# A change to a kernel

A Trainium2 kernel in Tile. Each change is traced through the code before it is run; then its result is given, and at the end why.

## The reference

~~~python
import numpy as np
import jax
import jax.numpy as jnp
def _softmax(x, axis=-1):
    return jax.nn.softmax(x, axis=axis)
def _gelu(x):
    return jax.nn.gelu(x, approximate=True)
def _silu(x):
    return jax.nn.silu(x)
def _sigmoid(x):
    return jax.nn.sigmoid(x)
def _layernorm(x, axis=-1, eps=1e-05):
    m = jnp.mean(x, axis=axis, keepdims=True)
    v = jnp.var(x, axis=axis, keepdims=True)
    return (x - m) / jnp.sqrt(v + eps)
def _scatter_add(tgt, idx, src, axis=0):
    return tgt.at[idx].add(src)
def _segment_sum(src, seg, n):
    return jax.ops.segment_sum(src, seg, n)
kernel_name = 'mk_prb_d1_jaxref_r4_58ec1c'
def setup_inputs(seed: int=0):
    np.random.seed(seed)
    _w = jnp.asarray
    def _L0_attn_setup():
        import jax, jax.numpy as jnp
        import numpy as np
        NUM_HEADS = 16
        D_MODEL = 256
        HEAD_DIM = D_MODEL // NUM_HEADS
        EPS = 1e-06
        def _feature_map(x):
            return jax.nn.elu(x) + 1.0
        key = jax.random.key(seed)
        ks = jax.random.split(key, 9)
        B, S, D = (4, 2048, D_MODEL)
        scale = 1.0 / np.sqrt(D)
        inputs_q = jax.random.normal(ks[0], (B, S, D), dtype=jnp.float32)
        Wq = jax.random.normal(ks[1], (D, D), dtype=jnp.float32) * scale
        Wk = jax.random.normal(ks[2], (D, D), dtype=jnp.float32) * scale
        Wv = jax.random.normal(ks[3], (D, D), dtype=jnp.float32) * scale
        Wo = jax.random.normal(ks[4], (D, D), dtype=jnp.float32) * scale
        bq = jnp.zeros((D,), jnp.float32)
        bk = jnp.zeros((D,), jnp.float32)
        bv = jnp.zeros((D,), jnp.float32)
        bo = jnp.zeros((D,), jnp.float32)
        return {'inputs_q': inputs_q, 'Wq': Wq, 'bq': bq, 'Wk': Wk, 'bk': bk, 'Wv': Wv, 'bv': bv, 'Wo': Wo, 'bo': bo}
    _L0_attn_in = _L0_attn_setup()
    def _L0_ffn_setup():
        import jax, jax.numpy as jnp
        import numpy as np
        MODEL_DIM = 256
        HIDDEN = 512
        NUM_GROUPS = 2
        EXPERTS_PER_GP = 4
        NUM_EXPERTS = NUM_GROUPS * EXPERTS_PER_GP
        TOP_K = 2
        B, T = (2, 512)
        def _swiglu(x):
            a, b = jnp.split(x, 2, axis=-1)
            return jax.nn.silu(a) * b
        key = jax.random.key(seed)
        ks = jax.random.split(key, 7)
        s = 0.02
        return {'x': jax.random.normal(ks[0], (B, T, MODEL_DIM), jnp.float32), 'w_in': jax.random.normal(ks[1], (HIDDEN * 2, MODEL_DIM), jnp.float32) * s, 'w_out': jax.random.normal(ks[2], (MODEL_DIM, HIDDEN), jnp.float32) * s, 'w1': jax.random.normal(ks[3], (HIDDEN * 2, MODEL_DIM), jnp.float32) * s, 'w2': jax.random.normal(ks[4], (NUM_EXPERTS, MODEL_DIM, HIDDEN), jnp.float32) * s, 'wg': jax.random.normal(ks[5], (NUM_GROUPS, MODEL_DIM), jnp.float32) * s, 'we': jax.random.normal(ks[6], (NUM_EXPERTS, MODEL_DIM), jnp.float32) * s, 'gb': jnp.zeros((NUM_GROUPS,), jnp.float32), 'eb': jnp.zeros((NUM_EXPERTS,), jnp.float32)}
    _L0_ffn_in = _L0_ffn_setup()
    _d = {'L0_attn_inputs_q': _L0_attn_in['inputs_q'], 'L0_attn_Wq': _L0_attn_in['Wq'], 'L0_attn_bq': _L0_attn_in['bq'], 'L0_attn_Wk': _L0_attn_in['Wk'], 'L0_attn_bk': _L0_attn_in['bk'], 'L0_attn_Wv': _L0_attn_in['Wv'], 'L0_attn_bv': _L0_attn_in['bv'], 'L0_attn_Wo': _L0_attn_in['Wo'], 'L0_attn_bo': _L0_attn_in['bo'], 'L0_ffn_w_in': _L0_ffn_in['w_in'], 'L0_ffn_w_out': _L0_ffn_in['w_out'], 'L0_ffn_w1': _L0_ffn_in['w1'], 'L0_ffn_w2': _L0_ffn_in['w2'], 'L0_ffn_wg': _L0_ffn_in['wg'], 'L0_ffn_we': _L0_ffn_in['we'], 'L0_ffn_gb': _L0_ffn_in['gb'], 'L0_ffn_eb': _L0_ffn_in['eb']}
    _x0 = _d['L0_attn_inputs_q']
    _d['L0_attn_inputs_q'] = jax.random.normal(jax.random.fold_in(jax.random.key(seed), 1), (16, 512, 256), dtype=_x0.dtype)
    del _x0
    return _d
def reference(L0_attn_inputs_q, L0_attn_Wq, L0_attn_bq, L0_attn_Wk, L0_attn_bk, L0_attn_Wv, L0_attn_bv, L0_attn_Wo, L0_attn_bo, L0_ffn_w_in, L0_ffn_w_out, L0_ffn_w1, L0_ffn_w2, L0_ffn_wg, L0_ffn_we, L0_ffn_gb, L0_ffn_eb):
    def _L0_attn_ref(inputs_q, Wq, bq, Wk, bk, Wv, bv, Wo, bo):
        import jax, jax.numpy as jnp
        import numpy as np
        NUM_HEADS = 16
        D_MODEL = 256
        HEAD_DIM = D_MODEL // NUM_HEADS
        EPS = 1e-06
        def _feature_map(x):
            return jax.nn.elu(x) + 1.0
        B, S, D = inputs_q.shape
        H, Dh = (NUM_HEADS, HEAD_DIM)
        q = (inputs_q @ Wq + bq).reshape(B, S, H, Dh)
        k = (inputs_q @ Wk + bk).reshape(B, S, H, Dh)
        v = (inputs_q @ Wv + bv).reshape(B, S, H, Dh)
        q = _feature_map(q)
        k = _feature_map(k)
        kv = jnp.einsum('bkhd,bkhm->bhdm', k, v)
        out = jnp.einsum('bqhd,bhdm->bqhm', q, kv)
        normalizer = jnp.einsum('bqhd,bkhd->bqh', q, k)
        normalizer = jnp.maximum(normalizer, EPS)
        out = out / normalizer[..., None]
        out = out.reshape(B, S, D)
        return out @ Wo + bo
    def _L0_ffn_ref(x, w_in, w_out, w1, w2, wg, we, gb, eb):
        import jax, jax.numpy as jnp
        import numpy as np
        MODEL_DIM = 256
        HIDDEN = 512
        NUM_GROUPS = 2
        EXPERTS_PER_GP = 4
        NUM_EXPERTS = NUM_GROUPS * EXPERTS_PER_GP
        TOP_K = 2
        B, T = (2, 512)
        def _swiglu(x):
            a, b = jnp.split(x, 2, axis=-1)
            return jax.nn.silu(a) * b
        Bs, Ts, C = x.shape
        S = Bs * Ts
        flat = x.reshape(S, C)
        shared = _swiglu(flat @ w_in.T) @ w_out.T
        g_probs = jax.nn.softmax(flat @ wg.T + gb, axis=-1)
        g_idx = jnp.argmax(g_probs, axis=-1)
        e_logits = flat @ we.T + eb
        egid = jnp.arange(NUM_EXPERTS) // EXPERTS_PER_GP
        masked = jnp.where(g_idx[:, None] == egid[None, :], e_logits, -jnp.inf)
        e_probs = jax.nn.softmax(masked, axis=-1)
        g_prob = jnp.take_along_axis(g_probs, g_idx[:, None], axis=1)
        p_expert = e_probs * g_prob
        topv, topi = jax.lax.top_k(p_expert, TOP_K)
        w_se = jnp.zeros((S, NUM_EXPERTS), x.dtype).at[jnp.arange(S)[:, None], topi].add(topv)
        h = _swiglu(flat @ w1.T)
        routed = jnp.zeros_like(shared)
        for e in range(NUM_EXPERTS):
            routed = routed + h * w_se[:, e:e + 1] @ w2[e].T
        return (shared + routed).reshape(Bs, Ts, C)
    x = L0_attn_inputs_q
    xn = _layernorm(x, axis=-1)
    x = x + _L0_attn_ref(xn, L0_attn_Wq, L0_attn_bq, L0_attn_Wk, L0_attn_bk, L0_attn_Wv, L0_attn_bv, L0_attn_Wo, L0_attn_bo) + _L0_ffn_ref(xn, L0_ffn_w_in, L0_ffn_w_out, L0_ffn_w1, L0_ffn_w2, L0_ffn_wg, L0_ffn_we, L0_ffn_gb, L0_ffn_eb)
    return x
_drawn_inputs = setup_inputs
def setup_inputs(seed=0):
    import zlib
    import numpy as np
    out = dict(_drawn_inputs(seed))
    spreads = {'L0_attn_bq': (0.0, 2.0),
     'L0_attn_bk': (0.0, 2.0),
     'L0_attn_bv': (0.0, 0.8),
     'L0_attn_bo': (0.0, 0.8),
     'L0_ffn_gb': (0.0, 0.8),
     'L0_ffn_eb': (0.0, 0.8)}
    factors = {'L0_attn_Wq': 55.32,
     'L0_attn_Wk': 28.52,
     'L0_ffn_w1': 8.0,
     'L0_ffn_w2': 8.0,
     'L0_ffn_wg': 8.0,
     'L0_ffn_we': 8.0,
     'L0_attn_Wv': 8.0,
     'L0_attn_Wo': 5.575,
     'L0_ffn_w_in': 8.0,
     'L0_ffn_w_out': 8.0}
    for name, (base, spread) in spreads.items():
        noise = np.random.default_rng([zlib.crc32(name.encode()), seed]).standard_normal(out[name].shape)
        drawn = base * np.exp(spread * noise) if base else spread * noise
        out[name] = jnp.asarray(drawn.astype(out[name].dtype))
    for name, factor in factors.items():
        out[name] = (out[name] * factor).astype(out[name].dtype)
    return out
~~~

## The kernel

This version passes the check below. Parts that the changes do not touch are left out, as marked.

~~~python
import itertools
from contextlib import ExitStack, nullcontext
import concourse.bass as bass
import concourse.tile as tile
from concourse import mybir
from concourse._compat import with_exitstack
from concourse.bass import ts
from concourse.masks import make_identity
FP = mybir.dt.float32
AF = mybir.ActivationFunctionType
ALU = mybir.AluOpType
AX = mybir.AxisListType
P = 128
LN_EPS = 1e-5
ATT_EPS = 1e-6
@with_exitstack
def block_kernel(
    ctx: ExitStack,
    tc: tile.TileContext,
    x: bass.AP,
    wq: bass.AP,
    wk: bass.AP,
    wv: bass.AP,
    wo: bass.AP,
    bq: bass.AP,
    bk: bass.AP,
    bv: bass.AP,
    bo: bass.AP,
    w_in: bass.AP,
    w1: bass.AP,
    w_out: bass.AP,
    w2: bass.AP,
    wg: bass.AP,
    we: bass.AP,
    gb: bass.AP,
    eb: bass.AP,
    out: bass.AP,
):
    nc = tc.nc
    B, S, D = x.shape
    G = wg.shape[1]
    E = we.shape[1]
    EG = E // G
    HID = w_out.shape[0]
    DH = 16
    KD = D // P
    KH = HID // P
    NT = S // P
    assert G == 2 and EG == 4 and D == 256 and S == 512
    PAIRS = [(g * EG + i, g * EG + i + d) for g in range(G) for d in range(1, EG) for i in range(EG - d)]
    NP = len(PAIRS)
    GP = NP // G
    TT = B * NT
    TILES = TT + NP - 1
    LINE = [0, 1, 2, 3, 0, 2, 1, 3]
    SPOT = [0, 1, 2, 4, 6, 3]
    NL = len(LINE)
    BASE = D + 2
    ROW = HID + BASE
    SURE, STEP = 67, 4
    AHEAD = 3
    TR = 5
    LIST = TT * P
    WORDS = 8
    FREE = 2 * LIST
    const = ctx.enter_context(tc.tile_pool(name="const", bufs=1))
    wp = ctx.enter_context(tc.tile_pool(name="weights", bufs=1))
    keep = ctx.enter_context(tc.tile_pool(name="keep", bufs=1))
    work = ctx.enter_context(tc.tile_pool(name="work", bufs=2))
    one = ctx.enter_context(tc.tile_pool(name="one", bufs=1))
    small = ctx.enter_context(tc.tile_pool(name="small", bufs=2))
    dram = ctx.enter_context(tc.tile_pool(name="dram", bufs=1, space=bass.MemoryType.DRAM))
    ps_mm = ctx.enter_context(tc.tile_pool(name="ps_mm", bufs=6, space=bass.MemoryType.PSUM))
    ps_y = ctx.enter_context(tc.tile_pool(name="ps_y", bufs=2, space=bass.MemoryType.PSUM))
    U32 = mybir.dt.uint32
    h_d = dram.tile([TT * P, ROW], FP, name="h_d")
    lists_d = dram.tile([NP * TT + TILES - TT + 1, P * WORDS], U32, name="lists_d")
    xn_d = [dram.tile([S, D], FP, name=f"xn_d_{i}") for i in range(2)]
    q_d = [dram.tile([S, D], FP, name=f"q_d_{i}") for i in range(2)]
    out_rows = out.rearrange("b s d -> (b s) d")
    x_all, kk_all, qq_all, xn_all = (
        keep.tile([P, 2, NT, D], FP, name=f"{n}_all") for n in ("x", "kk", "qq", "xn")
    )
    hs_all = keep.tile([P, KH, S], FP, name="hs_all")
    def load_x(b, pieces=1):
        xt = x_all[:, b % 2]
        n = NT // pieces
        for i in range(pieces):
            tc.keep_in_program_order(nc.sync.dma_start(
                out=xt[:, ts(i, n), :], in_=x[b, ts(i, n * P), :].rearrange("(t p) d -> p t d", p=P)
            ))
        return xt
    Q = 32
    NQ = P // Q
    def by_quadrant(a):
        return a.rearrange("p (q c i) -> p c q i", q=NQ, i=Q)
    eps_sb = const.tile([P, 1], FP)
    nc.gpsimd.memset(eps_sb, LN_EPS)
    ident = const.tile([P, P], FP)
    make_identity(nc, ident)
    xs = {0: load_x(0, NT)}
    KR = D + E + G
    wkr_sb = wp.tile([P, KD, KR], FP)
    w2_sb = wp.tile([P, KH, G * NL * D], FP)
    LATE = G * NL - 4
    def spare(i, n=1):
        first = (LATE + 2 * (i % 2)) * D
        return w2_sb[:, i // 2, first : first + n * HID]
    nc.scalar.dma_start(out=wkr_sb[:, :, D : D + E], in_=we.rearrange("(p c) e -> p c e", p=P))
    nc.scalar.dma_start(out=wkr_sb[:, :, D + E : KR], in_=wg.rearrange("(p c) e -> p c e", p=P))
    nc.scalar.dma_start(out=wkr_sb[:, :, 0:D], in_=wk.rearrange("(p c) f -> p c f", p=P))
    root = const.tile([P, 1], FP)
# ... lines 113 to 115 left out
    bkr_sb = const.tile([P, KR], FP)
# ... lines 117 to 119 left out
    bq_sb = const.tile([P, D], FP)
    nc.gpsimd.dma_start(out=bq_sb, in_=bq.partition_broadcast(P))
    bv_sb = const.tile([P, KD], FP)
# ... lines 123 to 126 left out
    bo_sb = const.tile([P, D], FP)
# ... lines 128 to 130 left out
    SEVEN = 7
    w1_in = [spare(i) for i in range(SEVEN)]
    win_sb = wp.tile([P, SEVEN, HID], FP)
# ... lines 134 to 139 left out
        rows = w.rearrange("(p c) f -> p c f", p=P)
# ... lines 141 to 143 left out
    wv_sb = wp.tile([P, KD, D], FP)
# ... lines 145 to 149 left out
    wo_sb = wp.tile([P, KD, D], FP)
# ... lines 151 to 154 left out
    wout_sb = wp.tile([P, KH, D], FP)
    nc.sync.dma_start(out=wout_sb, in_=w_out.rearrange("(c p) d -> p c d", p=P))
    def load_expert(i):
        W = HID // NQ
        for q in range(NQ):
            tc.keep_in_program_order(nc.sync.dma_start(
                out=w2_sb[ts(q, Q), :, ts(i, D)],
                in_=w2[ts(q, W), i // NL * EG + LINE[i % NL], :].rearrange("(c j) d -> j c d", j=Q),
            ))
    ones = const.tile([P, P], FP)
    nc.gpsimd.memset(ones, 1.0)
    headmask = const.tile([P, P], FP)
# ... lines 167 to 174 left out
    BF = mybir.dt.bfloat16
    ones_bf = const.tile([P, P], BF)
    nc.gpsimd.memset(ones_bf, 1.0)
    before = const.tile([P, P], BF)
# ... lines 179 to 182 left out
    place = const.tile([P, NT * G, EG], FP)
    for j in range(EG):
        nc.gpsimd.memset(place[:, :, j : j + 1], float(j))
    ids = const.tile([P, TT], U32)
    nc.gpsimd.iota(ids, pattern=[[P, TT]], base=0, channel_multiplier=1)
    lists_at = const.tile([P, NP], FP)
    nc.gpsimd.iota(lists_at, pattern=[[LIST, NP]], base=0, channel_multiplier=0,
                   allow_small_or_imprecise_dtypes=True)
    row = const.tile([P, 1], FP)
    nc.gpsimd.iota(row, pattern=[[0, 1]], base=0, channel_multiplier=P,
                   allow_small_or_imprecise_dtypes=True)
    first_slot = const.tile([P, TR], FP)
    nc.gpsimd.iota(first_slot, pattern=[[P, TR]], base=0, channel_multiplier=TR * P,
                   allow_small_or_imprecise_dtypes=True)
    steps = const.tile([P, NP], FP)
# ... lines 198 to 200 left out
    hot = keep.tile([P, TT, NP], BF)
    ahead_of = keep.tile([P, TT + 1, NP], BF)
    nc.gpsimd.memset(ahead_of[:, 0, :], 0.0)
    last_xn, last_copy = [], []
    def turn(to, rows, tag, b, parts):
        blocks = work.tile([P, S // Q, KD * Q], FP, tag="blocks", name=f"{tag}_{b}")
        for q in range(NQ):
            nc.sync.dma_start(
                out=blocks[ts(q, Q)],
                in_=rows[:, ts(q, KD * Q)].rearrange("(n j) m -> j n m", j=Q),
            )
        def place():
            return nc.vector.transpose(
                to.rearrange("p c (n j) -> p n c j", j=Q),
                blocks.rearrange(f"p n {parts} -> p n c i", i=Q),
            )
        return place
    def normalize(b):
        xt = xs[b]
        st = small.tile([P, NT, 6], FP, tag="st", name=f"st_{b}")
        mv = small.tile([P, NT, 2], FP, tag="mv", name=f"mv_{b}")
        sd = small.tile([P, NT], FP, tag="sd", name=f"sd_{b}")
        rs = small.tile([P, NT], FP, tag="rs", name=f"rs_{b}")
# ... lines 224 to 240 left out
        xnT = work.tile([P, KD, S], FP, tag="xnT", name=f"xnT_{b}")
# ... lines 242 to 244 left out
    def first():
        pin = tc.keep_in_program_order
        stats = []
        for b in range(2):
            stats.append([
                small.tile([P, NT, n], FP, tag=tag, name=f"{tag}_{b}")
# ... lines 251 to 253 left out
        lg = small.tile([P, NT, E + G], FP, tag="lg", name="lg_0")
        xnT = [work.tile([P, KD, S], FP, tag="xnT", name=f"xnT_{b}") for b in range(2)]
        pks, pqs = [], []
        def measure(b, t):
            st, mv, _, _ = stats[b]
            pin(nc.vector.bn_stats(out=st[:, t, :], in_=xs[b][:, t, :]))
            pin(nc.vector.bn_aggr(out=mv[:, t, :], in_=st[:, t, :]))
        def scale(b, t, n):
            _, mv, sd, rs = stats[b]
            pin(nc.scalar.activation(sd[:, t : t + n, 0], mv[:, t : t + n, 1], AF.Sqrt, bias=eps_sb))
            pin(nc.vector.reciprocal(rs[:, t : t + n], sd[:, t : t + n]))
            for i in range(t, t + n):
                last_xn[:] = [pin(nc.vector.tensor_scalar(
                    xn_all[:, b, i, :], xs[b][:, i, :], mv[:, i, 0:1], rs[:, i], ALU.subtract, ALU.mult
                ))]
        def place(b, t):
            pt = ps_mm.tile([P, KD, P], FP, tag="mm", name=f"pt_{b}_{t}")
            for c in range(KD):
                pin(nc.tensor.transpose(
                    pt[:, c, :], xn_all[:, b, t, :].rearrange("p (m c) -> p c m", c=KD)[:, c], ident
                ))
            last_copy[:] = [pin(nc.scalar.copy(xnT[b][:, :, ts(t, P)], pt))]
        def times(to, t, w):
            for k in range(KD):
                pin(nc.tensor.matmul(
                    to, lhsT=xnT[0][:, k, ts(t, P)], rhs=w[:, k, :], start=(k == 0), stop=(k == KD - 1)
                ))
        def keys(t):
            pks.append(ps_mm.tile([P, KR], FP, tag="mm", name=f"pk_0_{t}"))
            times(pks[t], t, wkr_sb)
        def queries(t):
            if t % 2 == 0:
                pqs.append(ps_y.tile([P, 2, D], FP, tag="py", name=f"pq_0_{t}"))
            times(pqs[-1][:, t % 2, :], t, wq_sb)
        def keep(t):
            pin(nc.vector.tensor_tensor(kk[:, t, :], pks[t][:, 0:D], bkr_sb[:, 0:D], ALU.add))
            pin(nc.vector.tensor_tensor(lg[:, t, :], pks[t][:, D:KR], bkr_sb[:, D:KR], ALU.add))
# ... lines 291 to 301 left out
        for t in range(2):
            keep(t)
        for t in range(NT):
            measure(1, t)
        for t in range(2, NT):
            keep(t)
        scale(1, 0, NT)
        for t in range(NT):
            place(1, t)
        for i, pq in enumerate(pqs):
            nc.vector.tensor_tensor(
                qq[:, 2 * i : 2 * i + 2, :], pq, bq_sb.unsqueeze(1).to_broadcast([P, 2, D]), ALU.add
            )
        return xnT, (qq, kk, lg)
    def residual(b):
        res = work.tile([P, NT, BASE], FP, tag="res", name=f"res_{b}")
        xt = xs.pop(b)
        for t in range(NT):
            nc.gpsimd.tensor_tensor(res[:, t, 0:D], xt[:, t, :], bo_sb, ALU.add)
        return res
    def feature_map(b, y, tag):
        low = one.tile([P, NT, D], FP, tag="low", name=f"{tag}_{b}")
        if tag == "km":
            nc.vector.tensor_scalar(low, y, 0.0, None, ALU.min)
            nc.scalar.activation(low, low, AF.Exp)
        else:
            nc.scalar.activation(low, y, AF.Relu, scale=-1.0)
            nc.scalar.activation(low, low, AF.Exp, scale=-1.0)
        return nc.vector.scalar_tensor_tensor(y, y, 0.0, low, ALU.max, ALU.add)
    def project(b, xnT):
        kk = kk_all[:, b % 2]
        qq = qq_all[:, b % 2]
        lg = small.tile([P, NT, E + G], FP, tag="lg", name=f"lg_{b}")
        for t in range(NT):
            pk = ps_mm.tile([P, KR], FP, tag="mm", name=f"pk_{b}_{t}")
# ... lines 337 to 344 left out
        for t2 in range(0, NT, 2):
            pq = ps_mm.tile([P, 2, D], FP, tag="mm", name=f"pq_{b}_{t2}")
# ... lines 347 to 357 left out
    def route(b, lg, res):
        def tl(n, tag):
            return small.tile([P, NT, n], FP, tag=tag, name=f"{tag}_{b}")
        def grouped(a):
            return a.rearrange("p t (g e) -> p t g e", g=G)
        def spread(a):
            return a.unsqueeze(3).to_broadcast([P, NT, G, EG])
# ... lines 365 to 385 left out
        nc.vector.tensor_tensor(
            grouped(pe), grouped(ex[:, :, 0:E]), spread(sm[:, :, 0:G]), ALU.mult
        )
        pf = pe.rearrange("p t (g e) -> p (t g) e", g=G)
        wins = small.tile([P, NT * G, EG], FP, tag="wins", name=f"wins_{b}")
        beats = small.tile([P, NT * G, EG - 1], FP, tag="beats", name=f"beats_{b}")
        nc.gpsimd.tensor_copy(wins, place)
        for s in range(1, EG):
            n = EG - s
# ... lines 395 to 399 left out
        sel = small.tile([P, NT * G, EG], FP, tag="sel", name=f"sel_{b}")
        nc.vector.scalar_tensor_tensor(
            sel, wins, EG - 2.5, gm.rearrange("p t g -> p (t g)").unsqueeze(2).to_broadcast([P, NT * G, EG]),
            ALU.is_ge, ALU.mult,
        )
        nc.vector.tensor_tensor(
            pe, pe, sm[:, :, G : G + 1].to_broadcast([P, NT, E]), ALU.mult
        )
        mine = hot[:, ts(b, NT), :]
        marks = mine.rearrange("p t (g c) -> p (t g) c", g=G)
        parts = small.tile([P, 2, NT * G, GP], FP, tag="parts", name=f"parts_{b}")
        c = 0
        for d in range(1, EG):
            n = EG - d
            nc.vector.tensor_tensor(
                marks[:, :, c : c + n], sel[:, :, 0:n], sel[:, :, d:EG], ALU.mult
            )
            i, j = (0, 1) if d < EG - 1 else (1, 0)
            nc.vector.tensor_tensor(
                parts[:, i, :, c : c + n], marks[:, :, c : c + n], pf[:, :, 0:n], ALU.mult
            )
            nc.vector.tensor_tensor(
                parts[:, j, :, c : c + n], marks[:, :, c : c + n], pf[:, :, d:EG], ALU.mult
            )
            c += n
        for i in range(2):
            nc.vector.tensor_reduce(
                res[:, :, D + i : D + i + 1],
                parts[:, i].rearrange("p (t g) c -> p t (g c)", g=G), AX.X, ALU.add,
            )
        for t in range(b * NT, (b + 1) * NT):
            nc.gpsimd.tensor_tensor(ahead_of[:, t + 1, :], ahead_of[:, t, :], hot[:, t, :], ALU.add)
    def clear_lists():
        free = work.tile([P, P * WORDS], U32, tag="blocks", name="free")
        nc.gpsimd.memset(free, FREE)
        R = lists_d.shape[0]
        for r in range(0, R, P):
            n = min(P, R - r)
            nc.sync.dma_start(out=lists_d[r : r + n, :], in_=free[0:n, :])
    entries = lists_d.rearrange("r (w o) -> (r w) o", o=1)
    def enlist(b):
        pr = ps_y.tile([P, NT, NP], FP, tag="py", name=f"pr_{b}")
        flat = pr.rearrange("p t c -> p (t c)")
        mine = hot[:, ts(b, NT), :]
        nc.tensor.matmul(flat, lhsT=before, rhs=mine.rearrange("p t c -> p (t c)"), start=True, stop=False)
        nc.tensor.matmul(
            flat, lhsT=ones_bf, rhs=ahead_of[:, ts(b, NT), :].rearrange("p t c -> p (t c)"),
            start=False, stop=True,
        )
        rk = small.tile([P, NT, NP], FP, tag="rk", name=f"rk_{b}")
        nc.vector.tensor_tensor(rk, pr, lists_at.unsqueeze(1).to_broadcast([P, NT, NP]), ALU.add)
        nc.vector.tensor_tensor(rk, rk, mine, ALU.mult)
        rf = small.tile([P, NT], FP, tag="rf", name=f"rf_{b}")
        nc.vector.tensor_reduce(rf, rk, AX.X, ALU.add)
        spot = small.tile([P, NT], U32, tag="spot", name=f"spot_{b}")
        nc.vector.tensor_scalar(spot, rf, float(WORDS), None, ALU.mult)
        for t in range(NT):
            put = nc.gpsimd.indirect_dma_start(
                out=entries,
                out_offset=bass.IndirectOffsetOnAxis(ap=spot[:, t : t + 1], axis=0),
                in_=ids[:, b * NT + t : b * NT + t + 1], in_offset=None,
            )
            tc.declare_no_dep(put.ins, group="lists", reason="every token has an entry of its own")
            tc.add_to_no_dep_group("lists", put.ins)
    def weight_sums(blocks, w12):
        w11, w21, w22, t1, t2, t3, t4 = blocks
        for to, p, m in ((t1, w12, w11), (t2, w22, t1), (t3, w22, w12), (t4, w21, t2)):
            tc.keep_in_program_order(nc.vector.tensor_tensor(to, p, m, ALU.subtract))
            yield
    def halves(xnT):
        return [[xnT[:, k, ts(m, S // 2)] for k in range(KD)] for m in range(2)]
    def token_sums(b, xnT):
        (x11, x12), (x21, x22) = halves(xnT)
        ss = one.tile([P, 4, S // 2], FP, tag="ss", name=f"ss_{b}")
        s1, s2, s3, s4 = (ss[:, i, :] for i in range(4))
        nc.vector.tensor_tensor(s1, x21, x22, ALU.add)
        nc.vector.tensor_tensor(s2, s1, x11, ALU.subtract)
        nc.vector.tensor_tensor(s3, x11, x21, ALU.subtract)
        nc.vector.tensor_tensor(s4, x12, s2, ALU.subtract)
        return [x11, x12, s4, x22, s1, s2, s3]
    def seven(name, product, view, room, done, then):
        tall, wide, lone = [None] * 2, [None] * 2, [None] * 2
        for u in range(2):
            tall[u], wide[u], lone[u] = (
                ps_mm.tile([P, HID], FP, tag="mm", name=f"{name}_{u}_{i}") for i in "twl"
# ... lines 485 to 489 left out
        )):
            to = lone[u] if i == 2 else wide[u] if i in (3, 5) else tall[u]
            product(to, u, i - 1, i in (1, 2, 5), i in (2, 3, 4))
            with tc.high_priority():
                if i == 1:
                    r1[u] = work.tile([P, HID], FP, tag="sa", name=f"r1_{name}_{u}")
# ... lines 496 to 509 left out
                elif i == 4:
                    sa = work.tile([P, HID], FP, tag="sa", name=f"sa_{name}_{u}")
# ... lines 512 to 515 left out
    def hidden_rows(b, xs7):
        rows = {}
        def product(to, u, i, start, stop):
            tc.keep_in_program_order(nc.tensor.matmul(
                to, lhsT=xs7[i][:, ts(u, P)], rhs=w1_in[W7[i]], start=start, stop=stop,
                skip_group_check=True,
            ))
        def room(u, half):
            rows[u, half] = work.tile([P, HID], FP, tag="hr", name=f"hr_{b}_{u}_{half}", bufs=4)
            return rows[u, half]
        def done(u, half, silu, product):
            nc.sync.dma_start(out=h_d[ts(b * NT + 2 * half + u, P), 0:HID], in_=rows[u, half])
        seven(f"phr_{b}", product, lambda a: a, room, done, lambda n: None)
    def hidden(b, xs7, then=lambda n: None):
        h = hs_all
        made = []
        def split(a):
            return a.rearrange("p (f j) -> p f j", f=2)
        def product(to, u, i, start, stop):
            for f in range(2):
                tc.keep_in_program_order(nc.tensor.matmul(
                    split(to)[:, f, :], lhsT=win_in[W7[i]][:, ts(2 * u + f, P)], rhs=xs7[i],
                    start=start and f == 0, stop=stop, skip_group_check=True,
                ))
        def room(u, half):
            return h[:, 2 * u : 2 * u + 2, ts(half, S // 2)]
        def done(u, half, silu, product):
            if half:
                made.append((silu, product))
        seven(f"phs_{b}", product, split, room, done, then)
        return h, made
    def first_rows(xnT):
        more = weight_sums(w1_in, w1_12)
        for t in range(NT):
            both = []
            for w in ((w1_in[0], w1_in[1]), (w1_12, w1_in[2])):
                ph = ps_mm.tile([P, HID], FP, tag="mm", name=f"phr_0_{t}_{len(both)}")
# ... lines 553 to 557 left out
            sa = work.tile([P, HID], FP, tag="sa", name=f"sa_hr_0_{t}")
            nc.scalar.activation(sa, both[0], AF.Silu)
            hr = work.tile([P, HID], FP, tag="hr", name=f"hr_0_{t}", bufs=4)
# ... lines 561 to 563 left out
    def first_hidden(xnT):
        more = weight_sums(win_in, win_12)
        for f in range(KH):
            both = []
            for w in ((win_in[0], win_in[1]), (win_12, win_in[2])):
                ph = ps_mm.tile([P, S], FP, tag="mm", name=f"phs_0_{f}_{len(both)}")
                for k in range(KD):
                    nc.tensor.matmul(
                        ph, lhsT=w[k][:, ts(f, P)], rhs=xnT[:, k, :], start=(k == 0), stop=(k == KD - 1)
                    )
                both.append(ph)
            sa = work.tile([P, S], FP, tag="sa", name=f"sa_hs_0_{f}")
            nc.scalar.activation(sa, both[0], AF.Silu)
            nc.vector.tensor_tensor(hs_all[:, f, :], both[1], sa, ALU.mult)
            next(more)
        return hs_all, None
    def key_sum(b, kk):
        k2 = one.tile([P, 2, D], FP, tag="k2", name=f"k2_{b}")
        nc.gpsimd.tensor_tensor(k2, kk[:, 0:2, :], kk[:, 2:4, :], ALU.add)
        nc.gpsimd.tensor_tensor(k2[:, 0, :], k2[:, 0, :], k2[:, 1, :], ALU.add)
        pks = ps_y.tile([P, D], FP, tag="py", name=f"pks_{b}")
        nc.tensor.matmul(pks, lhsT=ones, rhs=k2[:, 0, :], start=True, stop=True)
        ksb = work.tile([P, D], FP, tag="ksb", name=f"ksb_{b}")
        nc.vector.tensor_copy(ksb, pks)
        return ksb
    def summarize(b, xn, kk):
        pxk = ps_mm.tile([P, KD, D], FP, tag="mm", name=f"pxk_{b}")
        for c in range(KD):
            for t in range(NT):
                nc.tensor.matmul(
                    pxk[:, c, :], lhsT=xn[:, t, ts(c, P)], rhs=kk[:, t, :],
                    start=(t == 0), stop=(t == NT - 1),
                )
        xk = one.tile([P, KD, D], FP, tag="xk", name=f"xk_{b}")
        nc.scalar.copy(xk, pxk)
        return xk
    def small_sums(b, shape, name):
        if b + 2 >= B:
            return ps_y.tile(shape, FP, tag="py", name=f"{name}_{b}"), tc.keep_in_program_order
        return ps_mm.tile(shape, FP, tag="mm", name=f"{name}_{b}"), lambda step: step
    def values(b, xk, ksb):
        pvk, pin = small_sums(b, [P, KD, P], "pvk")
        for c in range(KD):
            for k in range(KD):
                pin(nc.tensor.matmul(
                    pvk[:, c, :], lhsT=wv_sb[:, k, ts(c, P)],
                    rhs=by_quadrant(xk[:, k, :])[:, c],
                    start=(k == 0), stop=(k == KD - 1),
                ))
        vk = one.tile([P, KD, P], FP, tag="vk", name=f"vk_{b}")
        with tc.high_priority():
            for c in range(KD):
                nc.vector.scalar_tensor_tensor(
                    vk[:, c, :].rearrange("p (q i) -> p q i", i=Q), by_quadrant(ksb)[:, c],
                    bv_sb[:, c : c + 1], pvk[:, c, :].rearrange("p (q i) -> p q i", i=Q),
                    ALU.mult, ALU.add,
                )
            nc.vector.tensor_tensor(
                vk, vk, headmask.unsqueeze(1).to_broadcast([P, KD, P]), ALU.mult
            )
        return vk
    def mix(b, vk):
        pm, pin = small_sums(b, [P, KD, D], "pm")
        for c in range(KD):
            pin(nc.tensor.matmul(
                pm[:, c, :], lhsT=vk[:, c, :], rhs=wo_sb[:, c, :], start=True, stop=True
            ))
        kvo = one.tile([P, KD, D], FP, tag="kvo", name=f"kvo_{b}")
        with tc.high_priority() if b + 2 >= B else nullcontext():
            nc.scalar.copy(kvo, pm)
        return kvo
    def attend(b, qq, ksb):
        H = D // DH
        qk = one.tile([P, NT, D], FP, tag="low", name=f"qk_{b}")
        nc.vector.tensor_tensor(qk, qq, ksb.unsqueeze(1).to_broadcast([P, NT, D]), ALU.mult)
        rz = small.tile([P, NT * H], FP, tag="rz", name=f"rz_{b}")
        nc.vector.tensor_reduce(
            rz, qk.rearrange("p t (h e) -> p (t h) e", e=DH), AX.X, ALU.add
        )
        nc.vector.tensor_scalar(rz, rz, ATT_EPS, None, ALU.max)
        nc.vector.reciprocal(rz, rz)
        nc.vector.tensor_tensor(
            qq.rearrange("p t (h e) -> p (t h) e", e=DH),
            qq.rearrange("p t (h e) -> p (t h) e", e=DH),
            rz.unsqueeze(2).to_broadcast([P, NT * H, DH]), ALU.mult,
        )
        nc.sync.dma_start(out=q_d[b % 2].rearrange("(t p) d -> p t d", p=P), in_=qq)
        qT = one.tile([P, KD, S], FP, tag="qT", name=f"qT_{b}")
        return qT, turn(qT, q_d[b % 2], "qb", b, "(c i)")
    def outputs(b, t, qT, kvo, hs):
        if b + 2 != B:
            po = ps_y.tile([P, D], FP, tag="py", name=f"po_{b}_{t}")
        else:
            po = ps_mm.tile([P, D], FP, tag="mm", name=f"po_{b}_{t}")
        parts = [(hs[:, f, ts(t, P)], wout_sb[:, f, :]) for f in range(KH)]
        parts += [(qT[:, c, ts(t, P)], kvo[:, c, :]) for c in range(KD)]
        if b + 2 == B:
            parts = parts[KH:] + parts[:KH]
        for i, (a, w) in enumerate(parts):
            nc.tensor.matmul(po, lhsT=a, rhs=w, start=(i == 0), stop=(i == len(parts) - 1))
        return po
    def gather(b, res, qT, kvo, hs, placed):
        for t in range(NT):
            po = outputs(b, t, qT, kvo, hs)
            with tc.issue_after(placed.ins) if placed and t > 1 else nullcontext():
                nc.vector.tensor_tensor(res[:, t, 0:D], po, res[:, t, 0:D], ALU.add)
            nc.sync.dma_start(out=h_d[ts(b * NT + t, P), HID:ROW], in_=res[:, t, :])
    def gather_last(b, res, qT, kvo, hs):
        pos = [ps_y.tile([P, 2, D], FP, tag="py", name=f"po_{b}_{i}") for i in range(NT // 2)]
        def add(parts, t, begin, end):
            for i, (a, w) in enumerate(parts):
                tc.keep_in_program_order(nc.tensor.matmul(
                    pos[t // 2][:, t % 2, :], lhsT=a, rhs=w, start=begin and i == 0 and t % 2 == 0,
                    stop=end and i == len(parts) - 1, skip_group_check=True,
                ))
        for t in range(NT):
            add([(qT[:, c, ts(t, P)], kvo[:, c, :]) for c in range(KD)], t, True, False)
        for t in range(NT):
            add([(hs[:, f, ts(t, P)], wout_sb[:, f, :]) for f in range(KH)], t, False, True)
        for i, po in enumerate(pos):
            to = res[:, 2 * i : 2 * i + 2, 0:D]
            with tc.high_priority():
                nc.vector.tensor_tensor(to, po, to, ALU.add)
            nc.sync.dma_start(
                out=h_d[ts(b * NT // 2 + i, 2 * P), HID:ROW].rearrange("(t p) h -> p t h", p=P),
                in_=res[:, 2 * i : 2 * i + 2, :],
            )
    def order():
        I32 = mybir.dt.int32
        pc = ps_y.tile([P, NP], FP, tag="py", name="pc")
        nc.tensor.matmul(pc, lhsT=ones_bf, rhs=ahead_of[:, TT, :], start=True, stop=True)
        pcs = keep.tile([P, NP], FP)
        nc.vector.tensor_copy(pcs, pc)
        ci = keep.tile([P, NP], I32)
        nc.vector.tensor_scalar(ci, pcs, float(P - 1), None, ALU.add)
        nc.vector.tensor_scalar(ci, ci, 7, 7, ALU.arith_shift_right, ALU.logical_shift_left)
        PAD = 8
        runs = [keep.tile([P, PAD + NP], FP, name=f"runs_{i}") for i in range(2)]
        for r in runs:
            nc.gpsimd.memset(r, 0.0)
        nc.vector.tensor_copy(runs[0][:, PAD:], ci)
        jump = keep.tile([P, NP], FP)
        nc.vector.tensor_scalar(jump, runs[0][:, PAD:], -1.0, float(LIST), ALU.mult, ALU.add)
        for i, d in enumerate((1, 2, 4, 8)):
            a, r = runs[i % 2], runs[(i + 1) % 2]
            nc.vector.tensor_tensor(r[:, PAD:], a[:, PAD:], a[:, PAD - d : PAD - d + NP], ALU.add)
        starts = runs[0][:, PAD - 1 : PAD - 1 + NP]
        at = keep.tile([P, TR, NP], FP)
        nc.vector.tensor_tensor(
            at, starts.unsqueeze(1).to_broadcast([P, TR, NP]),
            first_slot.unsqueeze(2).to_broadcast([P, TR, NP]), ALU.is_le,
        )
        nc.vector.tensor_tensor(
            at, steps.unsqueeze(1).to_broadcast([P, TR, NP]), at, ALU.mult
        )
        of = keep.tile([P, TR], FP)
        nc.vector.tensor_reduce(of, at, AX.X, ALU.add)
        where = keep.tile([P, TR], I32)
        nc.vector.tensor_copy(where, of)
        past = keep.tile([P, NP - 1], FP)
        nc.vector.tensor_scalar(past, starts[:, 1:], row, None, ALU.is_le)
        nc.vector.tensor_tensor(past, past, jump[:, 0 : NP - 1], ALU.mult)
        begin = keep.tile([P, 1], FP)
        nc.vector.tensor_reduce(begin, past, AX.X, ALU.add)
        part = keep.tile([P, 1], U32)
        nc.vector.tensor_scalar(part, begin, row, 1.0 / P, ALU.add, ALU.mult)
        got = work.tile([P, P * WORDS], U32, tag="blocks", name="got")
        nc.gpsimd.indirect_dma_start(
            out=got[0:TILES, :], out_offset=None, in_=lists_d,
            in_offset=bass.IndirectOffsetOnAxis(ap=part[0:TILES, :], axis=0),
        )
        tokens = keep.tile([P, P], FP)
        nc.vector.tensor_copy(
            tokens[0:TILES, :], got[0:TILES, :].rearrange("p (n w) -> p n w", w=WORDS)[:, :, 0]
        )
        yield
        pi = ps_y.tile([P, TILES], FP, tag="py", name="pi")
        nc.tensor.transpose(pi, tokens[0:TILES, :], ident[0:TILES, 0:TILES])
        filled = keep.tile([1, 1], I32)
        nc.vector.tensor_scalar(
            filled, runs[0][0:1, PAD + NP - 1 : PAD + NP], 1.0 / P, None, ALU.mult
        )
        source = keep.tile([P, TILES], U32)
        nc.vector.tensor_scalar(source, pi, float(TT * P - 1), None, ALU.min)
        goal = keep.tile([P, TILES], U32)
        nc.vector.tensor_copy(goal, pi)
        yield source, goal, where, filled
    regs = []
    rows_of = [a.rearrange("p a b c -> p (a b c)") for a in (qq_all, x_all, kk_all, xn_all)]
    class Tiles:
        def __init__(self, tiles, source, goal, where):
            self.tiles, self.source, self.goal, self.where = tiles, source, goal, where
            self.n = len(tiles)
        def rows(self):
            hg = rows_of[self.tiles[0] // 2 % len(rows_of)][:, 0 : 2 * ROW]
            self.hg = hg.rearrange("p (n r) -> p n r", n=2)
            for j, i in enumerate(self.tiles):
                nc.gpsimd.indirect_dma_start(
                    out=self.hg[:, j], out_offset=None, in_=h_d,
                    in_offset=bass.IndirectOffsetOnAxis(ap=self.source[:, i : i + 1], axis=0),
                )
            return self
        def turn(self, after=(None, None)):
            n, W = self.n, HID // NQ
            behind = [(lambda i=i: tc.issue_after(i.ins)) if i else nullcontext for i in after]
            self.hT = work.tile([P, KH, 2 * P], FP, tag="xnT", name=f"hT_{self.tiles[0]}")
            to = self.hT.rearrange("p c (n a j) -> p n c a j", n=2, a=NQ)[:, 0:n]
            near = 1
            there = work.tile([P, NQ - near, 2, W], FP, tag="blocks", name=f"hb_{self.tiles[0]}")
            for a in range(near, NQ):
                for q in range(NQ):
                    with behind[0]():
                        nc.scalar.copy(
                            there[ts(q, Q), a - near, 0:n, :], self.hg[ts(a, Q), 0:n, ts(q, W)]
                        )
            for a in range(near):
                for q in range(NQ):
                    with behind[1]():
                        nc.vector.transpose(
                            to[ts(q, Q), :, :, a, :],
                            self.hg[ts(a, Q), 0:n, ts(q, W)].rearrange("p n (c i) -> p n c i", i=Q),
                        )
            for a in range(near, NQ):
                with behind[1]():
                    nc.vector.transpose(
                        to[:, :, :, a, :],
                        there[:, a - near, 0:n, :].rearrange("p n (c i) -> p n c i", i=Q),
                    )
            return self
        def sums(self):
            for j, i in enumerate(self.tiles):
                if i % TR == 0:
                    _, regs[:] = nc.values_load_multi_w_load_instructions(
                        self.where[i // TR : i // TR + 1, :], engines=[mybir.EngineType.PE],
                        min_val=0, max_val=(G * NL - 2) * D,
                        skip_runtime_bounds_check_because="a sum of steps up to one of the pairs, whatever the counts",
                    )
                py = ps_mm.tile([P, 2, D], FP, tag="mm", name=f"py_{i}")
                for f in range(KH):
                    nc.tensor.matmul(
                        py.rearrange("p j d -> p (j d)"), lhsT=self.hT[:, f, ts(j, P)],
                        rhs=w2_sb[:, f, bass.ds(regs[i % TR], 2 * D)],
                        start=(f == 0), stop=(f == KH - 1),
                    )
                base = self.hg[:, j, HID:ROW]
                y = work.tile([P, D], FP, tag="y", name=f"y_{i}", bufs=4)
                nc.vector.scalar_tensor_tensor(
                    y, py[:, 0, :], base[:, D : D + 1], base[:, 0:D], ALU.mult, ALU.add
                )
                nc.vector.scalar_tensor_tensor(
                    y, py[:, 1, :], base[:, D + 1 : D + 2], y, ALU.mult, ALU.add
                )
                stored = nc.gpsimd.indirect_dma_start(
                    out=out_rows,
                    out_offset=bass.IndirectOffsetOnAxis(ap=self.goal[:, i : i + 1], axis=0),
                    in_=y, in_offset=None, bounds_check=TT * P - 1, oob_is_err=False,
                )
                tc.declare_no_dep(stored.ins, group="out", reason="no two tiles write to the same row")
                tc.add_to_no_dep_group("out", stored.ins)
    def front(b, xnT):
        res = residual(b)
        qq, kk, lg = project(b, xnT)
        route(b, lg, res)
        return res, qq, kk
    waiting = list(range(G * NL))
    first_xnT, (qq, kk, lg) = first()
    normed = {b: (xn_all[:, b], first_xnT[b], None) for b in range(2)}
    feature_map(0, kk, "km")
    with tc.issue_after(feature_map(0, qq, "qm").ins):
        res = residual(0)
    route(0, lg, res)
    fronts = {0: (res, qq, kk)}
    queries = {}
    xs[2] = load_x(2)
    clear_lists()
    for b in range(B):
        xn, xnT, _ = normed.pop(b)
        res, qq, kk = fronts.pop(b)
        if b + 1 < B:
            fronts[b + 1] = front(b + 1, normed[b + 1][1])
        if b + 2 == B:
            nc.sync.dma_start(
                out=h_d[ts(b + 1, S), HID:ROW].rearrange("(t p) h -> p t h", p=P), in_=fronts[b + 1][0]
            )
        if b + 1 == B:
            sums7 = token_sums(b, xnT)
            hidden_rows(b, sums7)
            for e in waiting:
                load_expert(e)
            tiles = [Tiles(list(range(i, min(i + 2, SURE))), *lists) for i in range(0, SURE, 2)]
        xk = summarize(b, xn, kk)
        if b == 0:
            sums = key_sum(0, kk)
            queries[0] = attend(0, qq, sums)
        if b + 2 < B:
            normed[b + 2] = normalize(b + 2)
        if b + 3 < B:
            xs[b + 3] = load_x(b + 3)
        if b == 0:
            first_rows(xnT)
        elif b + 1 < B:
            sums7 = token_sums(b, xnT)
            hidden_rows(b, sums7)
        ksb, (qT, turned) = sums, queries.pop(b)
        turned()
        if b + 1 < B:
            sums = key_sum(b + 1, fronts[b + 1][2])
            queries[b + 1] = attend(b + 1, fronts[b + 1][1], sums)
        if b == 0:
            enlist(0)
        if b + 1 < B:
            enlist(b + 1)
        if b + 1 == B:
            for w in tiles[:AHEAD]:
                w.rows()
        if b + 2 < B:
            hs, made = hidden(b, sums7) if b else first_hidden(xnT)
            kvo = mix(b, values(b, xk, ksb))
        else:
            def then(n):
                if n == 2:
                    made_of["vk"] = values(b, xk, ksb)
                if n == 8:
                    made_of["kvo"] = mix(b, made_of["vk"])
# ... lines 888 to 890 left out
        if b + 1 == B:
            for i, w in enumerate(tiles[: AHEAD - 1]):
                w.turn(made[i])
            gather_last(b, res, qT, kvo, hs)
        else:
            if b + 2 == B:
                steps_of_order = order()
                next(steps_of_order)
            gather(b, res, qT, kvo, hs, normed[b + 2][2]() if b + 2 < B else None)
            if b + 2 == B:
                *lists, filled = next(steps_of_order)
        for e in [e for e in waiting[:2] if e < LATE]:
            load_expert(waiting.pop(0))
    n = nc.values_load(
        filled, min_val=TT, max_val=TILES,
        skip_runtime_bounds_check_because="whole tiles for all tokens, a part of a tile more for a pair",
    )
    for w in tiles[: AHEAD - 1]:
        w.rows()
    for g, w in enumerate(tiles):
        if g + AHEAD < len(tiles):
            tiles[g + AHEAD].rows()
        if g + AHEAD - 1 < len(tiles):
            tiles[g + AHEAD - 1].turn()
        if g == 0:
            tiles[AHEAD - 1].rows()
        w.sums()
    def rest(i):
        if i < TILES:
            with tc.If(n > i):
                more = [
                    Tiles(list(range(j, min(j + 2, TILES))), *lists)
                    for j in range(i, min(i + STEP, TILES), 2)
                ]
                for w in more:
                    w.rows().turn()
                for w in more:
                    w.sums()
                rest(i + STEP)
    rest(SURE)
def kernel(**inputs):
    import numpy as np
    import concourse.bacc as bacc
    from concourse.bass_utils import run_bass_kernel_spmd
    attn = {k[len("L0_attn_"):]: np.asarray(v) for k, v in inputs.items() if k.startswith("L0_attn_")}
    ffn = {k[len("L0_ffn_"):]: np.asarray(v) for k, v in inputs.items() if k.startswith("L0_ffn_")}
    x = attn["inputs_q"]
    given = {
# ... lines 939 to 947 left out
    for name, a in given.items():
        a = np.ascontiguousarray(a)
        arrays[f"in_{name}"] = a
        aps[name] = nc.dram_tensor(
            f"in_{name}", a.shape, mybir.dt.from_np(a.dtype), kind="ExternalInput"
        ).ap()
    aps["out"] = nc.dram_tensor("out_0", x.shape, mybir.dt.from_np(x.dtype), kind="ExternalOutput").ap()
    with tile.TileContext(nc) as tc:
# ... lines 956 to 959 left out
~~~

## The check

Each version is built for the chip and then run in the instruction-level simulator with its race detector on. The run must end, and the outputs must be finite and agree with the reference within bounds. A version can fail by a data race, a semaphore race, a deadlock, NaN or inf, wrong values, a read of memory that it has not written, or a refusal by the build. The simulator fills memory that was never written with NaN and refuses most reads of bytes that still belong to an earlier tile. Tile gives a tile its slot at its first write; tiles of one tag take their slots in the order in which the code first writes them, while other ready work may be reordered; a deadlock over slots is found when the kernel is built. The race detector takes semaphore waits and drains, with what follows from them, as order. Queue order serves between TensorE's matmuls and transposes, except in the row-tile case below; on another engine it does not order a compute instruction's write after an earlier compute instruction's read, whatever the distance. It also counts as data races, when nothing orders them, two engines on one PSUM bank and 32-partition quadrant, reads included; two matmuls from different row tiles of one tiling mode into one bank and quadrant; and two Pool instructions in which different Q7 cores both read or both write the same 16 partitions, the cores being counted from each operand's start partition. A wait on an engine's compute instruction covers its earlier compute instructions. Most reads of SBUF or PSUM bytes last written under another tensor's name are refused, padding included.

## Change 1, to the kernel above

~~~diff
--- before.py
+++ after.py
@@ -55,8 +55,10 @@
     LINE = [0, 1, 2, 3, 0, 2, 1, 3]
     SPOT = [0, 1, 2, 4, 6, 3]
     NL = len(LINE)
-    BASE = D + 2
+    BASE = 2 + D + 1
     ROW = HID + BASE
+    LAST = D + 1
+    assert (HID + 2) % LAST == 0
     SURE, STEP = 67, 4
     AHEAD = 3
     TR = 5
@@ -317,7 +319,8 @@
         res = work.tile([P, NT, BASE], FP, tag="res", name=f"res_{b}")
         xt = xs.pop(b)
         for t in range(NT):
-            nc.gpsimd.tensor_tensor(res[:, t, 0:D], xt[:, t, :], bo_sb, ALU.add)
+            nc.gpsimd.tensor_tensor(res[:, t, 2 : 2 + D], xt[:, t, :], bo_sb, ALU.add)
+        nc.gpsimd.memset(res[:, :, 2 + D :], 0.0)
         return res
     def feature_map(b, y, tag):
         low = one.tile([P, NT, D], FP, tag="low", name=f"{tag}_{b}")
@@ -424,7 +427,7 @@
             c += n
         for i in range(2):
             nc.vector.tensor_reduce(
-                res[:, :, D + i : D + i + 1],
+                res[:, :, i : i + 1],
                 parts[:, i].rearrange("p (t g) c -> p t (g c)", g=G), AX.X, ALU.add,
             )
         for t in range(b * NT, (b + 1) * NT):
@@ -666,7 +669,7 @@
         for t in range(NT):
             po = outputs(b, t, qT, kvo, hs)
             with tc.issue_after(placed.ins) if placed and t > 1 else nullcontext():
-                nc.vector.tensor_tensor(res[:, t, 0:D], po, res[:, t, 0:D], ALU.add)
+                nc.vector.tensor_tensor(res[:, t, 2 : 2 + D], po, res[:, t, 2 : 2 + D], ALU.add)
             nc.sync.dma_start(out=h_d[ts(b * NT + t, P), HID:ROW], in_=res[:, t, :])
     def gather_last(b, res, qT, kvo, hs):
         pos = [ps_y.tile([P, 2, D], FP, tag="py", name=f"po_{b}_{i}") for i in range(NT // 2)]
@@ -681,7 +684,7 @@
         for t in range(NT):
             add([(hs[:, f, ts(t, P)], wout_sb[:, f, :]) for f in range(KH)], t, False, True)
         for i, po in enumerate(pos):
-            to = res[:, 2 * i : 2 * i + 2, 0:D]
+            to = res[:, 2 * i : 2 * i + 2, 2 : 2 + D]
             with tc.high_priority():
                 nc.vector.tensor_tensor(to, po, to, ALU.add)
             nc.sync.dma_start(
@@ -750,6 +753,7 @@
         yield source, goal, where, filled
     regs = []
     rows_of = [a.rearrange("p a b c -> p (a b c)") for a in (qq_all, x_all, kk_all, xn_all)]
+    rows_of.append(hs_all.rearrange("p a b -> p (a b)"))
     class Tiles:
         def __init__(self, tiles, source, goal, where):
             self.tiles, self.source, self.goal, self.where = tiles, source, goal, where
@@ -763,6 +767,13 @@
                     in_offset=bass.IndirectOffsetOnAxis(ap=self.source[:, i : i + 1], axis=0),
                 )
             return self
+        def bases(self):
+            for j, i in enumerate(self.tiles):
+                nc.gpsimd.indirect_dma_start(
+                    out=self.hg[:, j, HID + 2 :], out_offset=None,
+                    in_=h_d.rearrange("r (a w) -> (r a) w", w=LAST),
+                    in_offset=bass.IndirectOffsetOnAxis(ap=lasts[:, i : i + 1], axis=0),
+                )
         def turn(self, after=(None, None)):
             n, W = self.n, HID // NQ
             behind = [(lambda i=i: tc.issue_after(i.ins)) if i else nullcontext for i in after]
@@ -805,13 +816,14 @@
                         rhs=w2_sb[:, f, bass.ds(regs[i % TR], 2 * D)],
                         start=(f == 0), stop=(f == KH - 1),
                     )
-                base = self.hg[:, j, HID:ROW]
+                base = self.hg[:, j, HID + 2 : HID + 2 + D]
+                weights = self.hg[:, j, HID : HID + 2]
                 y = work.tile([P, D], FP, tag="y", name=f"y_{i}", bufs=4)
                 nc.vector.scalar_tensor_tensor(
-                    y, py[:, 0, :], base[:, D : D + 1], base[:, 0:D], ALU.mult, ALU.add
+                    y, py[:, 0, :], weights[:, 0:1], base, ALU.mult, ALU.add
                 )
                 nc.vector.scalar_tensor_tensor(
-                    y, py[:, 1, :], base[:, D + 1 : D + 2], y, ALU.mult, ALU.add
+                    y, py[:, 1, :], weights[:, 1:2], y, ALU.mult, ALU.add
                 )
                 stored = nc.gpsimd.indirect_dma_start(
                     out=out_rows,
@@ -835,7 +847,6 @@
     fronts = {0: (res, qq, kk)}
     queries = {}
     xs[2] = load_x(2)
-    clear_lists()
     for b in range(B):
         xn, xnT, _ = normed.pop(b)
         res, qq, kk = fronts.pop(b)
@@ -851,6 +862,11 @@
             for e in waiting:
                 load_expert(e)
             tiles = [Tiles(list(range(i, min(i + 2, SURE))), *lists) for i in range(0, SURE, 2)]
+            lasts = keep.tile([P, 2 * AHEAD], U32)
+            parts = ROW // LAST
+            nc.vector.tensor_scalar(
+                lasts, lists[0][:, 0 : 2 * AHEAD], float(parts), float(parts - 1), ALU.mult, ALU.add
+            )
         xk = summarize(b, xn, kk)
         if b == 0:
             sums = key_sum(0, kk)
@@ -869,15 +885,17 @@
         if b + 1 < B:
             sums = key_sum(b + 1, fronts[b + 1][2])
             queries[b + 1] = attend(b + 1, fronts[b + 1][1], sums)
-        if b == 0:
-            enlist(0)
-        if b + 1 < B:
+        if 0 < b < B - 1:
             enlist(b + 1)
         if b + 1 == B:
             for w in tiles[:AHEAD]:
                 w.rows()
         if b + 2 < B:
             hs, made = hidden(b, sums7) if b else first_hidden(xnT)
+            if b == 0:
+                clear_lists()
+            elif b < 3:
+                enlist(b - 1)
             kvo = mix(b, values(b, xk, ksb))
         else:
             def then(n):
@@ -905,15 +923,17 @@
         filled, min_val=TT, max_val=TILES,
         skip_runtime_bounds_check_because="whole tiles for all tokens, a part of a tile more for a pair",
     )
-    for w in tiles[: AHEAD - 1]:
+    EARLY = len(rows_of) - 1
+    for w in tiles[AHEAD:EARLY]:
         w.rows()
     for g, w in enumerate(tiles):
-        if g + AHEAD < len(tiles):
-            tiles[g + AHEAD].rows()
+        if g + EARLY < len(tiles):
+            tiles[g + EARLY].rows()
         if g + AHEAD - 1 < len(tiles):
             tiles[g + AHEAD - 1].turn()
         if g == 0:
-            tiles[AHEAD - 1].rows()
+            for v in tiles[:AHEAD]:
+                v.bases()
         w.sums()
     def rest(i):
         if i < TILES:
~~~

### Trace

1. The hunks, in order.
- Constants: `BASE` 258 to 259, `ROW` 770 to 771, new `LAST` = 257, and an assert.
- `residual`: the base moves to columns 2:258, with a Pool memset of column 258.
- `route`: the two weights move to columns 0 and 1.
- `gather`, `gather_last`: the add covers 2:258.
- `rows_of` gains `hs_all`, a fifth buffer.
- New `bases()`: an indirect load into `hg[:, j, 514:]` through a 257-wide view of `h_d`.
- `sums`: new slices.
- `clear_lists` moves into b = 0; `enlist` calls are re-timed.
- New tile `lasts` at b = 15.
- Final loop: `EARLY` = 4, no second `rows()` for tiles 0 to 2, `bases()` at g = 0.

2. Arithmetic of the view. HID + 2 = 514 = 2·257, so the assert holds, and ROW = 771 = 3·257. Row s of `h_d` begins at 771s; its third piece begins at 771s + 514 = 257(3s + 2). `lasts` is source·3 + 2, since `parts` = 3. Source 0 gives 2; source 8191 gives 24575, the last of 8192·3 = 24576 pieces. Values below 2^24 are exact in the fp32 that the Trainium skill, in its VectorE page, gives as the internal arithmetic. The destination `hg[:, j, 514:]` has 771 − 514 = 257 columns, equal to the source piece. The merge `(r a)` is contiguous because 3·257 is the row pitch.

3. Who writes all 259 columns of `res`? Columns 0 and 1 come from the two `tensor_reduce` calls with i = 0, 1; columns 2:258 from the Pool add; column 258 from `memset(res[:, :, 2 + D :], 0.0)`. They are disjoint, and both Pool instructions start at partition 0, so each core keeps its own partitions. `gather` stores `res[:, t, :]`, width 259, into `HID:ROW`, width 259. In `gather_last` the rearranged store is also 259 wide. Every column of `h_d` is written, the pad included.

4. Does any printed reader still use the old layout? `sums` takes `weights` at 512:514 and `base` at 514:770. With py[:, 0] goes weight column 0, as `parts[:, 0]` did before; pair order is unchanged. The omitted lines of `route` cannot be judged; every printed use of `res` is converted.

5. Does the early gather at b = 15 read finished data? `tiles[:AHEAD]` cover list tiles 0 to 5, which may hold tokens of any batch. For batch 15 the h columns come from `hidden_rows(b, sums7)`, traced before `rows()`. Its weights come from the store at b = 14 of `fronts[b + 1][0]`, after `front(15)` ran `residual` and `route`. So weights are final and the base is provisional. Batch 14 is stored by `gather` at b = 14. The provisional base must be replaced before `sums`.

6. Is it replaced? At g = 0, `for v in tiles[:AHEAD]: v.bases()` precedes `w.sums()`. It indexes `lasts` at i = 0..5, and `lasts` has 6 columns. The load reads `h_d` after `gather_last` was traced, so it depends on those stores; it overwrites 514:771 of the buffer that `rows()` filled, a tracked write after write. Dropping the second `rows()` loses only h and weights, both final by step 5. Copies and transposes in `turn` read columns 0:512, disjoint from `bases`.

7. `lasts` itself: `lists[0]` is `source`, bound at b = 14 by `*lists, filled = next(steps_of_order)`. Slice 0:6 of 75 is valid. The VectorE reads U32 and writes U32 in SBUF with float immediates, in the arithmetic of step 2. `parts` at outer scope does not touch the inner functions, which bind their own.

8. Five buffers. Groups 0..4 use qq, x, kk, xn, hs. Each holds 2048 fp32 columns; `hg` needs 1542. Before the loop, `tiles[3:4]` loads xn. At g = 0, `tiles[4].rows()` fills hs, last read by `gather_last`, traced earlier. At g = 1, group 5 fills qq, which group 0 left after `sums` at g = 0. At g = 10, group 14 takes buffer 4, as group 9 did, finished at g = 9. Last load: g = 29, group 33 into buffer 3, previously group 28. In `rest(67)`, tile 67 gives 33 % 5 = 3, after group 33's `sums`; 69 gives 4; 71 and 73 give 0 and 1. Two groups in one block never share a buffer. `hs_all` keeps its own name.

9. Coverage of `enlist`. b = 1..14 gives `enlist(2)`..`enlist(15)`. The branch `elif b < 3` gives `enlist(0)` at b = 1 and `enlist(1)` at b = 2. All sixteen occur once, the last before `order()` at b = 14. `hot` and all but the first slice of `ahead_of` for batch 2 come from `front(2)` earlier in b = 1; that first slice comes from `front(1)` at b = 0. `clear_lists` at b = 0 precedes every put; it is not in the group "lists", so each put keeps its dependency on the clear. The `py` tiles `pr` are read at once by one add, so two more per trip free their slots.

10. Slots of tag "blocks" (two), with `free` moved. At b = 0: `attend(0)` writes Q0; `normalize(2)` apparently writes N2 (its lines are partly left out); `turned()` frees Q0; `attend(1)` takes that slot as Q1. Then `free` is a third tile while N2 waits for `normed[b + 2][2]()` in `gather(0)`, traced later. Can this lock? The memset waits for the transpose that reads N2. That transpose needs N2's loads and an `xnT` slot, freed after `first_rows` and `first_hidden`. No printed line makes it depend on `free`, `lists_d` or a put; the first put is at b = 1. No "blocks" tile is first written between `free` and that transpose, and the Pool memset carries no `keep_in_program_order`. So the memset slides behind the transpose. The final loop has the same shape: `hT` of group 2 is first written before `sums` of group 0 releases its slot, two slots in all. No cycle found, though the omitted lines leave a little doubt.

11. Next "blocks" tile: `normalize(3)` at b = 1 follows `free` in order; Q1 is read by `turned()` later in b = 1. `free` is released by its DMAs alone, so N3 can take its slot. `attend(2)` comes after `turned()` for Q1. No cycle.

12. Space. `res` goes from 4128 to 4144 bytes, padded 4160, two slots: 64 more; `lasts` is 24 bytes, padded 32. Growth is about 96 bytes per partition. The printed tiles come to roughly 90192 weights + 46088 keep + 43136 work + 19456 one + about 10000 const and small = 208872, against about 212992. Omitted tiles prevent an exact total, but 96 bytes is small beside the gap.

13. Weighing: no fault is established. The riskiest new access is `bases()`, refreshing only the base while the weights stay from the early gather; it closes with the batch 15 store at b = 14 and with `lasts` = 3s + 2. The remaining doubts are the third "blocks" tile and the unformed space total. Forecast: the version passes.

Verdict before the run: it passes the check (chance of passing: 86 in 100).

### Result

The version passed the check. It also gave the right result on a Trainium2 chip.

## Why change 1 passed

A near version produced NaN or inf:

~~~text
NonfiniteError: h_d_81 has 512 nan elements, 0.516795865633075% of the runs that the gather moves
~~~

From that version to this one (the hunks that bear on the fault; 4 others are left out):

~~~diff
--- before.py
+++ after.py
@@ -56,8 +56,8 @@
     SPOT = [0, 1, 2, 4, 6, 3]
     NL = len(LINE)
-    BASE = D + 2
-    ROW = 3 * BASE
-    TAIL = 2 * BASE
-    assert TAIL >= HID
+    BASE = 2 + D + 1
+    ROW = HID + BASE
+    LAST = D + 1
+    assert (HID + 2) % LAST == 0
     SURE, STEP = 67, 4
     AHEAD = 3
@@ -320,5 +320,6 @@
         xt = xs.pop(b)
         for t in range(NT):
-            nc.gpsimd.tensor_tensor(res[:, t, 0:D], xt[:, t, :], bo_sb, ALU.add)
+            nc.gpsimd.tensor_tensor(res[:, t, 2 : 2 + D], xt[:, t, :], bo_sb, ALU.add)
+        nc.gpsimd.memset(res[:, :, 2 + D :], 0.0)
         return res
     def feature_map(b, y, tag):
@@ -669,6 +670,6 @@
             po = outputs(b, t, qT, kvo, hs)
             with tc.issue_after(placed.ins) if placed and t > 1 else nullcontext():
-                nc.vector.tensor_tensor(res[:, t, 0:D], po, res[:, t, 0:D], ALU.add)
-            nc.sync.dma_start(out=h_d[ts(b * NT + t, P), TAIL:ROW], in_=res[:, t, :])
+                nc.vector.tensor_tensor(res[:, t, 2 : 2 + D], po, res[:, t, 2 : 2 + D], ALU.add)
+            nc.sync.dma_start(out=h_d[ts(b * NT + t, P), HID:ROW], in_=res[:, t, :])
     def gather_last(b, res, qT, kvo, hs):
         pos = [ps_y.tile([P, 2, D], FP, tag="py", name=f"po_{b}_{i}") for i in range(NT // 2)]
@@ -684,9 +685,9 @@
             add([(hs[:, f, ts(t, P)], wout_sb[:, f, :]) for f in range(KH)], t, False, True)
         for i, po in enumerate(pos):
-            to = res[:, 2 * i : 2 * i + 2, 0:D]
+            to = res[:, 2 * i : 2 * i + 2, 2 : 2 + D]
             with tc.high_priority():
                 nc.vector.tensor_tensor(to, po, to, ALU.add)
             nc.sync.dma_start(
-                out=h_d[ts(b * NT // 2 + i, 2 * P), TAIL:ROW].rearrange("(t p) h -> p t h", p=P),
+                out=h_d[ts(b * NT // 2 + i, 2 * P), HID:ROW].rearrange("(t p) h -> p t h", p=P),
                 in_=res[:, 2 * i : 2 * i + 2, :],
             )
@@ -853,5 +855,5 @@
         if b + 2 == B:
             nc.sync.dma_start(
-                out=h_d[ts(b + 1, S), TAIL:ROW].rearrange("(t p) h -> p t h", p=P), in_=fronts[b + 1][0]
+                out=h_d[ts(b + 1, S), HID:ROW].rearrange("(t p) h -> p t h", p=P), in_=fronts[b + 1][0]
             )
         if b + 1 == B:
~~~

Each row gather in `rows()` moves all `ROW` columns of `h_d`, so every column needs a writer, even those no arithmetic uses. The width must also divide into pieces, so that `bases()` can fetch the last one through a reshaped view. That is where padding enters.

The near version padded between parts: `ROW = 3 * BASE` = 774 and `TAIL = 2 * BASE` = 516. The printed hidden stores cover 0:512 and the base stores cover `TAIL:ROW`, leaving columns 512:516 unwritten. Over 128 rows that is 512 elements. 512 / (128·774) = 0.5168 %, the share the message gives for `h_d_81`. The message does not name the gather; likely it is an early one from `rows()`.

This version sets `ROW = HID + BASE` = 771, so `HID:ROW` begins where the hidden part ends, and 771 = 3·257 still divides. One pad column remains inside `res`. `nc.gpsimd.memset(res[:, :, 2 + D :], 0.0)` writes it, and the 259-wide stores carry it to `h_d`.

The rule that moved elements must be finite comes from the message. No printed line of the near version computes on 512:516: `turn` reads 0:512, and its `base` slice, in a hunk left out, presumably starts at `TAIL` = 516. The harm is therefore likely confined to the checker; a chip run of the near version is not run.

The trace in hindsight. The forecast was right. Step 3 decided it: it names a writer for columns 0, 1, 2:258 and 258 of `res` and ends with "the pad included". Step 13 ranks `bases()` as riskiest, though the near failure concerned the unwritten gap that step 3 closes.

Step 9 is false in "two more per trip": trips b = 1 and 2 gain one `enlist` each, b = 0 loses two, and later trips are unchanged.

Step 10 rested on left-out lines of `normalize`, and step 12's total on an estimate for const and small. The build settles both doubts: slots and space sufficed. The batch 0 hidden store lies in left-out lines of `first_rows`; the pass shows no non-finite gather from it.

To carry over. When a DRAM row is padded so that a reshaped view divides it, check that every column a full-row gather moves has a writer, including pad columns that no arithmetic reads.
